# A change to a kernel

A Trainium2 kernel in raw Bass. Each change is traced through the code before it is run; then its result is given, and at the end why.

## The inputs

The reference program's inputs, by name, type and shape:

~~~text
x: float32 [16, 64, 512]
ctx_1024: float32 [16, 1601, 512]
L0_xattn_Wq1: float32 [512, 512]
L0_xattn_Wk1: float32 [512, 512]
L0_xattn_Wv1: float32 [512, 512]
L0_xattn_Wq2: float32 [512, 512]
L0_xattn_Wk2: float32 [512, 512]
L0_xattn_Wv2: float32 [512, 512]
L0_xattn_fc1_w: float32 [512, 512]
L0_xattn_fc1_b: float32 [512]
L0_xattn_fc2_w: float32 [512, 512]
L0_xattn_fc2_b: float32 [512]
L0_xattn_ln1_g: float32 [512]
L0_xattn_ln1_b: float32 [512]
L0_xattn_ln2_g: float32 [512]
L0_xattn_ln2_b: float32 [512]
L0_xattn_ln3_g: float32 [512]
L0_xattn_ln3_b: float32 [512]
L0_attn_W_in: float32 [1536, 512]
L0_attn_conv_w: float32 [768, 4]
L0_attn_conv_b: float32 [768]
L0_attn_W_gates: float32 [1536, 768]
L0_attn_b_gates: float32 [1536]
L0_attn_forget_base: float32 [768]
L0_attn_W_out: float32 [512, 768]
L0_ffn_gate_w: float32 [8, 512]
L0_ffn_gate_proj_w: float32 [8, 1024, 512]
L0_ffn_up_proj_w: float32 [8, 1024, 512]
L0_ffn_down_proj_w: float32 [8, 512, 1024]
~~~

## The kernel

This version passes the check below. Parts that the changes do not touch are left out, as marked.

~~~python
from contextlib import ExitStack
import concourse.bass as bass
from concourse import mybir
from concourse.alu_op_type import AluOpType as ALU
ACT = mybir.ActivationFunctionType
AX_X = mybir.AxisListType.X
F32 = mybir.dt.float32
U32 = mybir.dt.uint32
F32R = mybir.dt.float32r
I16 = mybir.dt.int16
P = 128
B, S, D = 16, 64, 512
T = B * S
NT = T // P
DC = D // P
SK = 1601
KT = SK // P
TAIL = SK - KT * P
KH = KT // 2
KA = KH * P + TAIL
HID = 768
HC = HID // P
NE, TOPK, FF = 8, 2, 1024
FC = FF // P
CAP = int(1.25 * T / NE)
SLOTS = TOPK * CAP
NS = -(-SLOTS // P)
RING, AHEAD = 4, 3
LAST = SLOTS - (NS - 1) * P
TRASH = NE * SLOTS
EPS = 1e-5
SCALE = float((D // 16) ** -0.5)
NEG = -1e38
FLOOR = -5e37
NATS = 3
PIECES = ((0, 512, 512), (512, KA - 512, KH * P - 512))
GROUPS = (((0, 1, 2, 3), 0), ((4, 5, KT), 512), ((6, 7, 8, 9), KA), ((10, 11), KA + 512))
ATANH_TERMS = 9
def dense_groups():
    g = [("m1", c) for c in range(DC)]
    g += [("t0", i) for i in range(NT)]
    g += [("gt", c, h) for h in range(2) for c in range(DC)]
    g += [("e", h) for h in range(2)]
    g += [("v", i) for i in range(NT)]
    g += [("len", h) for h in range(2)]
    g += [("m2", c) for c in range(DC)]
    g += [("pt", i) for i in range(NT)]
    g += [("z", i) for i in range(NT)]
    g += [("t1", i) for i in range(NT)]
    g += [("q", c, h) for h in range(2) for c in range(DC)]
    g += [("z2", i) for i in range(NT)]
    g += [("t2", i) for i in range(NT)]
    g += [("f1", c, h) for h in range(2) for c in range(DC)]
    g += [("f2", i) for i in range(NT)]
    g += [("t4", i) for i in range(NT)]
    g += [("xh", c, h) for c in range(HC) for h in range(2)]
    g += [("ga", c, h) for c in range(HC) for h in range(2)]
    g += [("fg", c, h) for c in range(HC) for h in range(2)]
    g += [("ig", c, h) for h in range(2) for c in range(HC)]
    g += [("wo", i) for i in range(NT)]
    g += [("t5", i) for i in range(NT)]
    g += [("lg",), ("rk",)]
    return g
def perceiver_program(nc, a, out):
    with ExitStack() as ctx:
        def sb(name, shape, dt=F32):
            return ctx.enter_context(nc.sbuf_tensor(name, shape, dt))
        def sem(name):
            return ctx.enter_context(nc.semaphore(name))
        ps = ctx.enter_context(nc.psum_tensor("ps", [P, 8, 512], F32))
# ... lines 71 to 73 left out
        def bank(*g):
            return ps[:, group_at[g][0], :]
        def wait_bank_free(pe, *g):
            k, use = group_at[g]
            if use:
                pe.wait_ge(evacuated[k], use)
        def wait_filled(eng, *g):
            eng.wait_ge(filled[group_at[g][0]], group_at[g][1] + 1)
        def wait_evacuated(eng, *g):
            eng.wait_ge(evacuated[group_at[g][0]], group_at[g][1] + 1)
        def signals_filled(ins, *g):
            ins.then_inc(filled[group_at[g][0]], 1)
        def signals_evacuated(ins, *g):
            ins.then_inc(evacuated[group_at[g][0]], 1)
        BIG = 39016
        base = -(-nc.sbuf_base // 32) * 32
        big = sb("big", [P, BIG])
        xr = sb("xr", [P, NT, D])
        hr = sb("hr", [P, NT, D])
        ident = sb("ident", [P, P])
# ... lines 94 to 131 left out
        s_work = sb("s_work", [P, 2, 12])
        def at(off, *shape):
            n = 1
            for x in shape:
                n *= x
            assert off + n <= BIG, (off, shape)
            v = big[:, off:off + n]
            if len(shape) == 2:
                v = v.rearrange("p (a b) -> p a b", b=shape[1])
            return v
        def rounded(name, off, *shape):
            n = 1
            for x in shape:
                n *= x
            assert off + n <= BIG, (off, shape)
            return nc.alloc_sbuf_tensor_at(name, [P, *shape], F32R, offset=base + 4 * off)
        HT = 34920
        hT = at(HT, DC, T)
        wq1T, wk1T, m1 = at(6656, DC, D), at(8704, DC, D), at(10752, DC, D)
        wq2T, wk2T, gT = at(12800, DC, D), at(14848, DC, D), at(27712, DC, T)
        wv1, sP, m2, vv = at(31808, DC, D), at(33856, NT, P), at(21504, DC, D), at(17408, NT, D)
        ne, pad, sT = at(6656, NT, P), at(7680, NT, P), at(8704, NT, P)
        own, cmask, kidx_self, sel = (at(16896 + k * P, P) for k in range(4))
        zeros = at(23552, D)
        CW = (KT + 1) * D
        nat = [at(o, KT + 1, D) for o in (0, CW, 17408)]
        qT = at(13312, DC, T)
        cTd = [at(24064 + j * 2 * SK, 2, SK) for j in range(2)]
        cTp = at(30468, 2, SK)
        es, kpad = at(33670, KA + 1), at(34504, KA + 1)
        pts, osb = at(35338, KH + 1, P), at(36234, D)
        wv2 = at(CW, DC, D)
        fc1, fc2, f1T = at(CW + 2048, DC, D), at(CW + 4096, DC, D), at(17408, DC, T)
        wout, wga, win, alp = at(0, HC, D), at(4096, HC, 2 * HID), at(27712, DC, 2 * HID), at(27712, HC, T)
        xhc, gel = at(13312, HC, T), at(19456, HC, T)
        bet = [at(o, T) for o in (25600, 26624, 33856, HT, HT + 1024, HT + 2048)]
        hflat = hr[:].rearrange("p i d -> p (i d)")
        raw = [hflat[:, j * T:(j + 1) * T] for j in range(2)]
        sgi = [hflat[:, 2 * T + j * 512:2 * T + (j + 1) * 512] for j in range(2)]
        UW = (2 * DC) * P + D
        wraw = [at(4096 + j * UW, UW) for j in range(RING)]
        wsplit = [[rounded(f"w{j}{part}", 13312 + (2 * j + part) * UW, UW) for part in range(2)] for j in range(RING)]
        sg = [at(25600 + j * SLOTS, SLOTS) for j in range(2)]
        hid = [at(26240 + j * SLOTS, SLOTS) for j in range(2)]
        hsplit = [rounded(f"hsplit{j}", 26880 + j * 2 * SLOTS, 2 * SLOTS) for j in range(2)]
        xsplit = [[rounded(f"x{j}{part}", 28800 + (2 * j + part) * DC * SLOTS, DC, SLOTS) for part in range(2)]
                  for j in range(2)]
        yg = [at(33920 + j * 2 * D, TOPK, D) for j in range(4)]
        ytail = at(38016, D)
        ye = [at(j * NS * D, NS, D) for j in range(2)]
        xe = [hflat[:, j * NS * D:(j + 1) * NS * D].rearrange("p (s d) -> p s d", d=D) for j in range(2)]
        xs = nc.dram_tensor("xs", (TRASH + TOPK * T, D), F32, kind="Internal").ap()
        ys = nc.dram_tensor("ys", (TRASH, D), F32, kind="Internal").ap()
        x_in = [sem(f"x_in{j}") for j in range(4)]
        consts_in, lnw_in, wq1_in, wq2_in, wv1_in = map(sem, ("consts_in", "lnw_in", "wq1_in", "wq2_in", "wv1_in"))
        wv2_in, fc_in, win_in, wga_in, wout_in = map(sem, ("wv2_in", "fc_in", "win_in", "wga_in", "wout_in"))
        zero_set, xs_zeroed, consts_set = sem("zero_set"), sem("xs_zeroed"), sem("consts_set")
        ln_stats, ln_mv, ln_veps, ln_rstd, ln_norm, ln_gain, ln_out = map(
            sem, ("ln_stats", "ln_mv", "ln_veps", "ln_rstd", "ln_norm", "ln_gain", "ln_out"))
        res_sum, res_half = sem("res_sum"), sem("res_half")
        sa_step, sa_cnt, sa_shift, sa_exp, sa_prob = map(sem, ("sa_step", "sa_cnt", "sa_shift", "sa_exp", "sa_prob"))
        nat_in = [sem(f"nat_in{k}") for k in range(NATS)]
        ct_in = [sem(f"ct_in{j}") for j in range(2)]
        ct_done = [sem(f"ct_done{s}") for s in range(2)]
        ct_evac = [sem(f"ct_evac{s}") for s in range(2)]
        pad_cleared, e_done, cnt_done, misc_done, misc_read = map(
            sem, ("pad_cleared", "e_done", "cnt_done", "misc_done", "misc_read"))
        len_step, shifted, bias_done, exp_done = map(sem, ("len_step", "shifted", "bias_done", "exp_done"))
        st_step, gap_done, factor_done, norm_done = map(sem, ("st_step", "gap_done", "factor_done", "norm_done"))
        pt_done = [sem(f"pt_done{s}") for s in range(2)]
        pt_evac = [sem(f"pt_evac{s}") for s in range(2)]
        pv_done, o_copied, o_done, o_evac = map(sem, ("pv_done", "o_copied", "o_done", "o_evac"))
        conv_step, conv_done, lac_step, lac_done = map(sem, ("conv_step", "conv_done", "lac_step", "lac_done"))
        alpha_done, square_done, alpha_reset, beta_done = map(sem, ("alpha_done", "square_done", "alpha_reset", "beta_done"))
# ... lines 206 to 217 left out
        LAC_STEPS = 2 + 3 + 2 + 2 * (ATANH_TERMS - 2) + 4
        block = ctx.enter_context(nc.Block())
        @block.sync
        def _(sp):
            def load(dst, src, signal):
                sp.dma_start(dst, src).then_inc(signal, 16)
            def weights(dst, src, signal):
                load(dst, src.rearrange("(c p) n -> p c n", p=P), signal)
# ... lines 226 to 229 left out
            for j in range(1, 4):
                load(xr[:, 2 * j:2 * j + 2, :], x_rows[:, 2 * j:2 * j + 2, :], x_in[j])
            for t, name in ((ident[:], "ident"), (own, "own"), (cmask, "cmask"), (kidx_self, "kidx_self"),
                            (sel, "sel"), (tri[:], "tri"), (ones[:], "ones"), (convw[:], "convw"), (fc1b[:], "fc1b"),
                            (convb[:], "convb"), (bgate[:], "bgate"), (fbase[:], "fbase"), (gwT[:], "gwT"),
                            (slot_at[:], "slot_at"), (eidx[:], "eidx"), (kidx[:], "kidx"),
                            (first_rows[:], "first_rows"), (swap[:], "swap"), (fold[:], "fold")):
                load(t, a[name], consts_in)
            weights(wv1, a["wv1"], wv1_in)
            weights(wq2T, a["wq2T"], wq2_in)
            weights(wk2T, a["wk2T"], wq2_in)
            load(lnw[:], a["lnw"].partition_broadcast(P), lnw_in)
            def load_context(n):
                k = n % NATS
                load(nat[k][:, 0:KT, :], a["ctx"][n, 0:KT * P, :].rearrange("(p k) d -> p k d", k=KT), nat_in[k])
                load(nat[k][0:TAIL, KT, :], a["ctx"][n, KT * P:SK, :], nat_in[k])
            def load_columns(n):
                load(cTd[n % 2], a["ctxT"][n], ct_in[n % 2])
            load_context(0)
            load_columns(0)
            for h in range(2):
                for c in range(DC):
                    wait_evacuated(sp, "q", c, h)
            sp.wait_ge(xs_zeroed, 16)
            load_context(1)
            load_columns(1)
            load_context(2)
            sp.wait_ge(e_done, 1)
            load_columns(2)
            for n in range(B - 3):
                sp.wait_ge(e_done, n + 2)
                load_columns(n + 3)
                sp.wait_ge(pv_done, n + 1)
                load_context(n + 3)
            sp.wait_ge(pv_done, B - 2)
            weights(wv2, a["wv2"], wv2_in)
            weights(fc1, a["fc1_w"], fc_in)
            weights(fc2, a["fc2_w"], fc_in)
            sp.wait_ge(pv_done, B)
            weights(win, a["w_inT"], win_in)
            weights(wout, a["w_outT"], wout_in)
            for i in range(NT):
                wait_filled(sp, "f2", i)
            weights(wga, a["w_gatesT"], wga_in)
            def load_unit(n, f, first=False):
                if not first:
                    sp.wait_ge(w_low, n * FC + (f - RING + 1))
                load(wraw[f % RING], a["w_units"][bass.ds(n * FC + f, 1), :, :].rearrange("o p w -> (o p) w"),
                     w_in[f % RING])
            def load_rows(n, j):
                rows = xs[bass.ds(n * SLOTS, SLOTS), :]
                load(xe[j][:, 0:NS - 1, :], rows[0:(NS - 1) * P, :].rearrange("(s p) d -> p s d", p=P), xe_in[j])
                load(xe[j][0:LAST, NS - 1, :], rows[(NS - 1) * P:SLOTS, :], xe_in[j])
            for c in range(HC):
                for h in range(2):
                    wait_filled(sp, "ig", c, h)
            for f in range(RING):
                load_unit(0, f, first=True)
            for i in range(NT):
                wait_filled(sp, "wo", i)
            sp.wait_ge(scattered, 16 * NT * TOPK)
            load_rows(0, 0)
            load_rows(1, 1)
            for f in range(RING, FC):
                load_unit(0, f)
            def expert_loads(n, j, last=False):
                for f in range(FC):
                    load_unit(n, f)
                    if f == 0 and not last:
                        sp.wait_ge(xt_done, n * NS)
                        load_rows(n + 1, 1 - j)
            with sp.Fori(0, NE // 2 - 1) as i:
# ... lines 302 to 305 left out
            for i in range(NT):
                sp.wait_ge(out_ready, i + 1)
                sp.dma_start(out_rows[:, i, :], xr[:, i, :]).then_inc(out_done, 16)
            sp.wait_ge(out_done, 16 * NT)
        @block.tensor
        def _(pe):
            def product(g, cols, pairs):
                wait_bank_free(pe, *g)
                for k, (lhsT, rhs) in enumerate(pairs):
                    mm = nc.tensor.matmul(bank(*g)[:, 0:cols], lhsT, rhs, start=(k == 0), stop=(k == len(pairs) - 1))
                signals_filled(mm, *g)
            def transpose_rows(g, rows):
                wait_bank_free(pe, *g)
                for c in range(DC):
                    mm = nc.tensor.transpose(bank(*g)[:, c * P:(c + 1) * P], rows[:, c * P:(c + 1) * P], ident[:])
                signals_filled(mm, *g)
            def tok(i):
                return slice(i * P, (i + 1) * P)
            def half(h):
                return slice(h * 512, (h + 1) * 512)
            pe.wait_ge(wq1_in, 32)
# ... lines 327 to 369 left out
                wait_evacuated(pe, "m2", c)
            for h in range(2):
                for i in range(4 * h, 4 * h + 4):
                    wait_evacuated(pe, "t1", i)
                for c in range(DC):
                    product(("q", c, h), 512, [(m2[:, d, tok(c)], hT[:, d, half(h)]) for d in range(DC)])
            for h in range(2):
                for c in range(DC):
                    wait_evacuated(pe, "q", c, h)
            def transpose_context(n):
                k = n % NATS
                pe.wait_ge(nat_in[k], 32 * (n // NATS + 1))
                for g, (tiles, _) in enumerate(GROUPS):
                    for side in range(2):
                        if 4 * n + g:
                            pe.wait_ge(ct_evac[side], 4 * n + g)
                        d = slice((2 + side) * P, (3 + side) * P)
                        for q, t in enumerate(tiles):
                            m = P if t < KT else TAIL
                            mm = nc.tensor.transpose(ps[:, side, q * P:q * P + m], nat[k][0:m, t, d], ident[0:m, 0:m])
                        mm.then_inc(ct_done[side], 1)
            def scores(n):
                pe.wait_ge(ct_in[n % 2], 16 * (n // 2 + 1))
                for side in range(2):
                    pe.wait_ge(ct_evac[side], 4 * n + 4)
                if n:
                    pe.wait_ge(shifted, n)
                else:
                    pe.wait_ge(pad_cleared, 1)
                for piece, (lo, *widths) in enumerate(PIECES):
                    for d in range(DC):
                        cT = cTd[n % 2] if d < 2 else cTp
                        for half in range(2):
                            col, w = half * KA + lo, widths[half]
                            mm = nc.tensor.matmul(ps[half * S:half * S + S, 2 + piece, 0:w], qT[:, d, n * S:(n + 1) * S],
                                                  cT[:, d % 2, col:col + w], start=(d == 0), stop=(d == DC - 1))
                mm.then_inc(e_done, 1)
            def transpose_probabilities(n):
                pe.wait_ge(exp_done, n + 1)
                for t in range(KH + 1):
                    m = P if t < KH else TAIL
                    mm = nc.tensor.transpose(ps[0:m, 4 + t // 4, (t % 4) * P:(t % 4 + 1) * P],
                                             es[:, t * P:t * P + m], ident[:])
                    if t == 3:
                        mm.then_inc(pt_done[0], 1)
                mm.then_inc(pt_done[1], 1)
            def values(n):
                k = n % NATS
                pe.wait_ge(pt_evac[0], n + 1)
                pe.wait_ge(pt_evac[1], 2 * n + 2)
                if n:
                    pe.wait_ge(o_copied, n)
                for t in range(KH):
                    for half in range(2):
                        mm = nc.tensor.matmul(ps[half * S:half * S + S, 6, :], pts[:, t, half * S:half * S + S],
                                              nat[k][:, half * KH + t, :], start=(t == 0), stop=(half == 1 and t == KH - 1))
                mm = nc.tensor.matmul(ps[0:S, 6, :], pts[0:TAIL, KH, 0:S], nat[k][0:TAIL, KT, :], start=False, stop=True)
                mm.then_inc(pv_done, 1)
            def transpose_output(n):
                pe.wait_ge(o_copied, n + 1)
                pe.wait_ge(misc_read, n + 2)
                for d in range(DC):
                    mm = nc.tensor.matmul(ps[:, 7, d * S:(d + 1) * S], osb[:, d * P:(d + 1) * P], fold[:],
                                          start=True, stop=True)
                mm.then_inc(o_done, 1)
            def exchange(n):
                if n >= 2:
                    pe.wait_ge(o_evac, n - 1)
                if n:
                    pe.wait_ge(misc_read, n)
                    mm = nc.tensor.matmul(ps[:, 7, 260:262], swap[:], s_stat[:, (n - 1) % 2, 0:2], start=True, stop=True)
                if n < B:
                    pe.wait_ge(cnt_done, n + 1)
                    mm = nc.tensor.matmul(ps[:, 7, 262:263], first_rows[:], s_cnt[:, n % 2:n % 2 + 1], start=True, stop=True)
                mm.then_inc(misc_done, 1)
            transpose_context(0)
            for n in range(B + 1):
                if n < B:
                    scores(n)
                if n:
                    transpose_probabilities(n - 1)
                if n >= 2:
                    transpose_output(n - 2)
                if n + 1 < B:
                    transpose_context(n + 1)
                exchange(n)
                if n:
                    values(n - 1)
            transpose_output(B - 1)
            pe.wait_ge(wv2_in, 16)
            pe.wait_ge(o_evac, B)
            for i in range(NT):
                product(("z2", i), 512, [(qT[:, d, tok(i)], wv2[:, d, :]) for d in range(DC)])
            for i in range(NT):
                pe.wait_ge(ln_out, NT + i + 1)
# ... lines 465 to 510 left out
            W = TOPK * NE
# ... lines 512 to 517 left out
            def slots(s):
                return P if s < NS - 1 else LAST
            def transpose_slots(n, j, s, first=False):
                if s == 0:
                    pe.wait_ge(xe_in[j], n["half"] * 32 + 32)
                if not (first and s == 0):
                    pe.wait_ge(xt_low, n["n"] * NS + s)
# ... lines 525 to 531 left out
                mm.then_inc(xt_done, 1)
            def gate_up(n, j, f, first=False):
                pe.wait_ge(w_low, n["n"] * FC + (f + 1))
                if f == 0:
# ... lines 536 to 538 left out
                for part in range(2):
# ... lines 540 to 545 left out
                    mm.then_inc(gu_done, 1)
            def down(n, f, first=False):
                pe.wait_ge(hid_low, n["n"] * (2 * FC) + (2 * f + 2))
                h, wh, wl = hsplit[f % 2], wsplit[f % RING][0][:, 2 * DC * P:UW], wsplit[f % RING][1][:, 2 * DC * P:UW]
# ... lines 550 to 558 left out
                mm.then_inc(down_done, 1)
            def expert(n, j, nxt, first=False, last=False):
                for f in range(FC):
                    if f < FC - 1:
                        gate_up(n, j, f + 1, first)
                    elif not last:
                        gate_up(nxt, 1 - j, 0)
                    down(n, f, first)
                    if f in (1, 3, 4) and not last:
                        transpose_slots(nxt, 1 - j, (f - 1 + 1) // 2)
            def nth(n, half):
                return {"n": n, "half": half}
            wait_evacuated(pe, "rk")
# ... lines 572 to 580 left out
        def _(act):
            def copy_out(dst, src_bank, g):
                wait_filled(act, *g)
                signals_evacuated(nc.scalar.copy(dst, src_bank), *g)
            def transposed_out(name, i):
                copy_out(hT[:, :, i * P:(i + 1) * P], bank(name, i).rearrange("p (c t) -> p c t", t=P), (name, i))
# ... lines 587 to 597 left out
            for h in range(2):
                act.wait_ge(sa_shift, h + 1)
                hs = slice(4 * h, 4 * h + 4)
                nc.scalar.activation(sP[:, hs, :], sP[:, hs, :], ACT.Exp, scale=SCALE).then_inc(sa_exp, 1)
            for c in range(2, DC):
                copy_out(m2[:, c, :], bank("m2", c), ("m2", c))
            for i in range(NT):
                copy_out(sT[:, i, :], bank("pt", i)[:, 0:P], ("pt", i))
            for i in range(NT):
                transposed_out("t1", i)
            for h in range(2):
                for c in range(DC):
                    copy_out(qT[:, c, h * 512:(h + 1) * 512], bank("q", c, h), ("q", c, h))
            def columns_out(n):
                for g, (tiles, col) in enumerate(GROUPS):
                    w = sum(P if t < KT else TAIL for t in tiles)
                    act.wait_ge(ct_done[0], 4 * n + g + 1)
                    nc.scalar.copy(cTp[:, 0, col:col + w], ps[:, 0, 0:w]).then_inc(ct_evac[0], 1)
            def probabilities_out(n):
                act.wait_ge(pt_done[1], n + 1)
                nc.scalar.copy(pts[:, 4:KH, :], ps[:, 5, 0:2 * P].rearrange("p (t q) -> p t q", q=P)).then_inc(pt_evac[1], 1)
                nc.scalar.copy(pts[0:TAIL, KH, :], ps[0:TAIL, 5, 2 * P:3 * P]).then_inc(pt_evac[1], 1)
            def output_out(n):
                act.wait_ge(o_done, n + 1)
                nc.scalar.copy(qT[:, :, n * S:(n + 1) * S],
                               ps[:, 7, 0:DC * S].rearrange("p (c q) -> p c q", q=S)).then_inc(o_evac, 1)
            def probabilities(n):
                j = n % 2
                act.wait_ge(bias_done, n + 1)
                nc.scalar.activation(es[:, 0:KA], es[:, 0:KA], ACT.Exp, bias=s_work[:, j, 0:1], scale=SCALE,
                                     accum_out=s_stat[:, j, 1:2]).then_inc(exp_done, 1)
            def factors(n):
                j = n % 2
                act.wait_ge(gap_done, n + 1)
                nc.scalar.activation(s_work[:, j, 4:6], s_work[:, j, 2:4], ACT.Exp, scale=SCALE).then_inc(factor_done, 1)
            def output_copy(n):
                j = n % 2
                act.wait_ge(norm_done, n + 1)
                act.wait_ge(pv_done, n + 1)
                nc.scalar.activation(osb, ps[:, 6, :], ACT.Copy, scale=s_work[:, j, 10:11]).then_inc(o_copied, 1)
            columns_out(0)
            for n in range(B + 1):
                if n:
                    probabilities_out(n - 1)
                if n >= 2:
                    output_out(n - 2)
                if n + 1 < B:
                    columns_out(n + 1)
                if n < B:
                    probabilities(n)
                if n:
                    factors(n - 1)
                    output_copy(n - 1)
            output_out(B - 1)
            for i in range(NT):
                transposed_out("t2", i)
            for h in range(2):
                for c in range(DC):
                    wait_filled(act, "f1", c, h)
                    signals_evacuated(nc.scalar.activation(f1T[:, c, h * 512:(h + 1) * 512], bank("f1", c, h),
                                                           ACT.Relu, bias=fc1b[:, c:c + 1]), "f1", c, h)
            act.wait_ge(lac_step, 2)
# ... lines 660 to 696 left out
            nc.scalar.activation(lg[:], lg[:], ACT.Exp).then_inc(rt_exp, 1)
            def split_high(n, f, first=False):
                act.wait_ge(w_in[f % RING], n * (16 * FC // RING) + (16 * (f // RING) + 16))
                if not first:
                    act.wait_ge(down_done, n * FC + (f - RING + 1))
                nc.scalar.copy(wsplit[f % RING][0][:], wraw[f % RING]).then_inc(w_high, 1)
            def slots_out(n, j, s):
                m = P if s < NS - 1 else LAST
                act.wait_ge(xt_done, n * NS + (s + 1))
                nc.scalar.copy(xsplit[j][0][:, :, s * P:s * P + m],
                               ps[:, 7, 0:DC * m].rearrange("p (c m) -> p c m", m=m)).then_inc(xt_high, 1)
            def tail_out(n, first=False):
                act.wait_ge(down_done, n * FC + FC)
                if not first:
                    act.wait_ge(y_evac, n * NS)
                nc.scalar.copy(ytail[0:LAST, :], ps[LAST:P, 4 + NS - 1, :]).then_inc(tail_high, 1)
            def expert(n, j, first=False, last=False, second=False):
                for f in range(FC):
                    act.wait_ge(gu_done, n * (2 * FC) + (2 * f + 1))
                    if not (first and f < 2):
                        act.wait_ge(hid_done, n * FC + (f - 1))
                    nc.scalar.activation(sg[f % 2], ps[:, f % 2, 0:SLOTS], ACT.Silu).then_inc(silu_done, 1)
                    act.wait_ge(hid_done, n * FC + (f + 1))
                    if not (first and f < 2):
                        act.wait_ge(down_done, n * FC + (f - 1))
                    nc.scalar.copy(hsplit[f % 2][:, 0:SLOTS], hid[f % 2]).then_inc(hid_high, 1)
                    if f == 0 and not first:
                        tail_out(n - 1, second)
# ... lines 725 to 743 left out
        def _(dve):
            V = nc.vector
            def norm_stats(L, i, src):
                n = L * NT + i + 1
                V.bn_stats(stats[:, i, :], src).then_inc(ln_stats, 1)
                dve.wait_ge(ln_stats, n)
                V.bn_aggr(mv[:, i, :], stats[:, i, :]).then_inc(ln_mv, 1)
            def norm_apply(L, i, src):
                dve.wait_ge(ln_rstd, L * NT + i + 1)
                V.tensor_scalar(hr[:, i, :], src, mv[:, i, 0:1], rstd[:, i:i + 1],
                                ALU.subtract, ALU.mult).then_inc(ln_norm, 1)
            def bc(col):
                return col.unsqueeze(2).to_broadcast([P, 4, P])
            def mask4(m):
                return m.unsqueeze(1).to_broadcast([P, 4, P])
# ... lines 759 to 767 left out
            def chained(ins):
                steps[0] += 1
                ins.then_inc(sa_step, 1)
                dve.wait_ge(sa_step, steps[0])
# ... lines 772 to 797 left out
            def residual(name, i, into):
                wait_filled(dve, name, i)
                ins = V.tensor_tensor(into, into, bank(name, i), ALU.add)
                signals_evacuated(ins, name, i)
                wait_evacuated(dve, name, i)
            for i in range(NT):
                residual("z", i, hr[:, i, :])
                norm_stats(1, i, hr[:, i, :])
                if i:
                    norm_apply(1, i - 1, hr[:, i - 1, :])
            norm_apply(1, NT - 1, hr[:, NT - 1, :])
            for h in range(2):
                for c in range(DC):
                    wait_evacuated(dve, "q", c, h)
            V.memset(ps[S:P, 3, PIECES[1][2]:PIECES[1][1]], 0.0).then_inc(pad_cleared, 1)
            e_cols = ps[:, 2:4, :].rearrange("p b k -> p (b k)")[:, 0:KA]
            def columns_out(n):
                for g, (tiles, col) in enumerate(GROUPS):
                    w = sum(P if t < KT else TAIL for t in tiles)
                    dve.wait_ge(ct_done[1], 4 * n + g + 1)
                    V.tensor_copy(cTp[:, 1, col:col + w], ps[:, 1, 0:w]).then_inc(ct_evac[1], 1)
            def count_keys(n):
                dve.wait_ge(e_done, n + 1)
                V.tensor_scalar(kpad[:, 0:KA], e_cols, 0.0, None, ALU.not_equal,
                                ALU.add, accum_out=s_cnt[:, n % 2:n % 2 + 1]).then_inc(cnt_done, 1)
            def probabilities_out(n):
                dve.wait_ge(pt_done[0], n + 1)
                V.tensor_copy(pts[:, 0:4, :], ps[:, 4, :].rearrange("p (t q) -> p t q", q=P)).then_inc(pt_evac[0], 1)
            def exchanged(n):
                dve.wait_ge(misc_done, n + 1)
                lo, hi = (0 if n else 2), (3 if n < B else 2)
                V.tensor_copy(s_stat[:, (n + 1) % 2, 2 + lo:2 + hi], ps[:, 7, 260 + lo:260 + hi]).then_inc(misc_read, 1)
                dve.wait_ge(misc_read, n + 1)
            def shift(n):
                j = n % 2
                length, c = s_stat[:, (n + 1) % 2, 4:5], s_work
                V.reciprocal(c[:, j, 11:12], length).then_inc(len_step, 1)
                V.tensor_scalar(kpad[:, 0:KA], kidx[:, 0:KA], length, NEG, ALU.is_ge, ALU.mult).then_inc(len_step, 1)
                dve.wait_ge(len_step, 3 * n + 2)
                V.tensor_tensor(c[:, j, 11:12], c[:, j, 11:12], length, ALU.mult).then_inc(len_step, 1)
                if n:
                    dve.wait_ge(pt_done[1], n)
                V.tensor_tensor_reduce(es[:, 0:KA], e_cols, kpad[:, 0:KA], 1.0, FLOOR, ALU.add, ALU.max,
                                       s_stat[:, j, 0:1]).then_inc(shifted, 1)
                dve.wait_ge(shifted, n + 1)
                V.tensor_scalar(c[:, j, 0:1], s_stat[:, j, 0:1], -SCALE, None, ALU.mult).then_inc(bias_done, 1)
# ... lines 844 to 851 left out
                V.tensor_tensor(c[:, j, 6:8], c[:, j, 4:6], sums, ALU.mult).then_inc(st_step, 1)
                dve.wait_ge(st_step, 4 * n + 2)
                V.tensor_tensor(c[:, j, 8:9], c[:, j, 6:7], c[:, j, 7:8], ALU.add).then_inc(st_step, 1)
                dve.wait_ge(st_step, 4 * n + 3)
                V.reciprocal(c[:, j, 9:10], c[:, j, 8:9]).then_inc(st_step, 1)
                dve.wait_ge(st_step, 4 * n + 4)
                dve.wait_ge(len_step, 3 * n + 3)
                V.scalar_tensor_tensor(c[:, j, 10:11], c[:, j, 9:10], c[:, j, 11:12], c[:, j, 4:5],
                                       ALU.mult, ALU.mult).then_inc(norm_done, 1)
            columns_out(0)
            for n in range(B + 1):
                if n:
                    probabilities_out(n - 1)
                if n < B:
                    count_keys(n)
                if n + 1 < B:
                    columns_out(n + 1)
                exchanged(n)
                if n < B:
                    shift(n)
                if n:
                    normaliser(n - 1)
            dve.wait_ge(lnw_in, 16)
            for i in range(NT):
                residual("z2", i, hr[:, i, :])
                norm_stats(2, i, hr[:, i, :])
# ... lines 878 to 881 left out
            def lac_chained(ins):
                lsteps[0] += 1
                ins.then_inc(lac_step, 1)
                dve.wait_ge(lac_step, lsteps[0])
# ... lines 886 to 921 left out
            for c in range(HC):
# ... lines 923 to 928 left out
                for k in range(3):
                    back = 3 - k
                    dve.wait_ge(conv_step, 3 * c + k + 1)
                    V.scalar_tensor_tensor(dst[:, :, back:S], src[:, :, 0:S - back], convw[:, c, k:k + 1],
                                           dst[:, :, back:S], ALU.mult, ALU.add)\
                        .then_inc(conv_step if k < 2 else conv_done, 1)
            for c in range(HC):
                dve.wait_ge(alpha_done, c + 1)
# ... lines 937 to 961 left out
            def rt_chained(ins):
                rsteps[0] += 1
                ins.then_inc(rt_step, 1)
                dve.wait_ge(rt_step, rsteps[0])
            def over_e(col, n=NT):
                return col.unsqueeze(2).to_broadcast([P, n, NE])
            wait_filled(dve, "lg")
# ... lines 969 to 1003 left out
            V.tensor_copy(gath[:], rt[:, 6, :]).then_inc(idx_done, 1)
            def split_low(n, f, first=False):
                dve.wait_ge(w_high, n * FC + (f + 1))
                V.tensor_tensor(wsplit[f % RING][1][:], wraw[f % RING], wsplit[f % RING][0][:].bitcast(F32),
                                ALU.subtract).then_inc(w_low, 1)
            def slots_low(n, j, s):
                m = P if s < NS - 1 else LAST
                dve.wait_ge(xt_high, n * NS + (s + 1))
                V.tensor_tensor(xsplit[j][1][:, :, s * P:s * P + m], ps[:, 7, 0:DC * m].rearrange("p (c m) -> p c m", m=m),
                                xsplit[j][0][:, :, s * P:s * P + m].bitcast(F32), ALU.subtract).then_inc(xt_low, 1)
            def results_out(n, j, half):
                dve.wait_ge(down_done, n * FC + FC)
                if half is not None:
                    dve.wait_ge(y_out[j], half * 32)
                for s in range(NS - 1):
                    V.tensor_copy(ye[j][:, s, :], ps[:, 4 + s, :]).then_inc(y_evac, 1)
                dve.wait_ge(tail_high, n + 1)
                V.tensor_tensor(ye[j][0:LAST, NS - 1, :], ps[0:LAST, 4 + NS - 1, :], ytail[0:LAST, :],
                                ALU.add).then_inc(y_evac, 1)
            def expert(n, j, half=None, first=False, last=False):
                for f in range(FC):
                    dve.wait_ge(gu_done, n * (2 * FC) + (2 * f + 2))
                    dve.wait_ge(silu_done, n * FC + (f + 1))
                    if not (first and f < 2):
                        dve.wait_ge(hid_low, n * (2 * FC) + (2 * f - 2))
                    V.tensor_tensor(hid[f % 2], sg[f % 2], ps[:, 2 + f % 2, 0:SLOTS], ALU.mult).then_inc(hid_done, 1)
                    dve.wait_ge(hid_high, n * FC + (f + 1))
                    h = hsplit[f % 2]
# ... lines 1032 to 1052 left out
            for i in range(NT):
                dve.wait_ge(yg_in[i % 4], 32 * (i // 4 + 1))
                for k in range(TOPK):
                    V.scalar_tensor_tensor(xr[:, i, :], yg[i % 4][:, k, :], rt[:, 1, TOPK * i + k:TOPK * i + k + 1],
                                           xr[:, i, :], ALU.mult, ALU.add).then_inc(mix_step if k == 0 else out_ready, 1)
                    if k == 0:
                        dve.wait_ge(mix_step, i + 1)
        @block.gpsimd
        def _(pool):
            G = nc.gpsimd
# ... lines 1063 to 1066 left out
            pool.dma_start(xs[0:TRASH, :].rearrange("(r p) d -> p r d", p=P),
                           zeros.unsqueeze(1).to_broadcast([P, TRASH // P, D])).then_inc(xs_zeroed, 16)
            pool.wait_ge(consts_set, 2)
            def norm_scale(L, i):
                n = L * NT + i + 1
                pool.wait_ge(ln_mv, n)
                G.tensor_scalar(veps[:, i:i + 1], mv[:, i, 1:2], EPS, None, ALU.add).then_inc(ln_veps, 1)
                pool.wait_ge(ln_veps, n)
                G.tensor_tensor(rstd[:, i:i + 1], veps[:, i:i + 1], consts[:, 0:1], ALU.pow).then_inc(ln_rstd, 1)
            def gain_and_bias(L, i):
                w = 2 * (L - 1)
                pool.wait_ge(ln_norm, L * NT + i + 1)
                G.tensor_tensor(hr[:, i, :], hr[:, i, :], lnw[:, w, :], ALU.mult).then_inc(ln_gain, 1)
                pool.wait_ge(ln_gain, (L - 1) * NT + i + 1)
                G.tensor_tensor(hr[:, i, :], hr[:, i, :], lnw[:, w + 1, :], ALU.add).then_inc(ln_out, 1)
            def norms(L, gained):
                for i in range(NT):
                    norm_scale(L, i)
                    if gained and i:
                        gain_and_bias(L, i - 1)
                if gained:
                    gain_and_bias(L, NT - 1)
# ... lines 1089 to 1096 left out
            pool.wait_ge(ln_norm, 6 * NT)
            pool.wait_ge(xs_zeroed, 16)
            for i in range(NT):
                for k in range(TOPK):
                    G.indirect_dma_start(xs, bass.IndirectOffsetOnAxis(scat[:, TOPK * i + k:TOPK * i + k + 1], 0),
                                         hr[:, i, :], None).then_inc(scattered, 16)
            def store(n, j):
                pool.wait_ge(y_evac, n * NS + NS)
                rows = ys[bass.ds(n * SLOTS, SLOTS), :]
                pool.dma_start(rows[0:(NS - 1) * P, :].rearrange("(s p) d -> p s d", p=P),
                               ye[j][:, 0:NS - 1, :]).then_inc(y_out[j], 16)
                pool.dma_start(rows[(NS - 1) * P:SLOTS, :], ye[j][0:LAST, NS - 1, :]).then_inc(y_out[j], 16)
# ... lines 1109 to 1120 left out
_OUT = "out"
def kernel(**inputs):
# ... lines 1123 to 1127 left out
    def cols(w, n):
        return np.ascontiguousarray(w.reshape(n, P).T)
# ... lines 1130 to 1138 left out
    columns = np.concatenate([keys_a, keys_b])
    arrays = {
# ... lines 1141 to 1148 left out
        "bgate": cols(v["L0_attn_b_gates"], 2 * HC), "fbase": cols(v["L0_attn_forget_base"], HC),
        "gwT": v["L0_ffn_gate_w"].T.reshape(DC, P, NE).transpose(1, 0, 2),
        "w_units": np.concatenate(
            [w.reshape(NE, FC, P, DC, P).transpose(0, 1, 4, 3, 2).reshape(NE * FC, P, DC * P)
             for w in (v["L0_ffn_gate_proj_w"], v["L0_ffn_up_proj_w"])]
            + [v["L0_ffn_down_proj_w"].transpose(0, 2, 1).reshape(NE * FC, P, D)], axis=2),
        "ident": np.eye(P, dtype=f), "own": same.astype(f),
        "cmask": np.where(same & (keys <= rows), f(0), f(NEG)), "kidx_self": np.broadcast_to(keys % S, (P, P)).astype(f),
        "sel": (rows == (keys // S) * S).astype(f), "tri": (rows <= keys).astype(f), "ones": np.ones((P, P), f),
        "slot_at": np.stack([np.broadcast_to(CAP * k_of - 1, (P, NT, TOPK)), TRASH + T * k_of + t_of], 1)
        .reshape(P, 2, NT * TOPK).astype(f),
        "eidx": np.broadcast_to(np.arange(NE), (P, NT * TOPK, NE)).astype(f),
        "kidx": np.repeat(kidx, S, axis=0).astype(np.int16),
        "ctxT": v["ctx_1024"][:, columns, 0:2 * P].reshape(B, SK, 2, P).transpose(0, 3, 2, 1).reshape(B, P, 2 * SK),
        "first_rows": np.broadcast_to(rows % S == 0, (P, P)).astype(f), "swap": (rows == (keys + S) % P).astype(f),
        "fold": (rows % S == np.arange(S)[None, :]).astype(f),
    }
    arrays = {k: np.ascontiguousarray(x) for k, x in arrays.items()}
    nc = bacc.Bacc("TRN2", target_bir_lowering=False, num_devices=1)
    a = {k: nc.dram_tensor("in_" + k, x.shape, mybir.dt.from_np(x.dtype), kind="ExternalInput").ap() for k, x in arrays.items()}
    out = nc.dram_tensor(_OUT, (T, D), F32, kind="ExternalOutput").ap()
    perceiver_program(nc, a, out)
    r = run(nc, [{"in_" + k: x for k, x in arrays.items()}], core_ids=[0])
    return r.results[0][_OUT].reshape(B, S, D)
~~~

## The check

Each version is built for the chip and then run in the instruction-level simulator with its race detector on. The run must end, and the outputs must be finite and agree with the reference within bounds. A version can fail by a data race, a semaphore race, a deadlock, NaN or inf, wrong values, a read of memory that it has not written, or a refusal by the build. The simulator fills memory that was never written with NaN and refuses most reads of bytes that still belong to an earlier tile.

## Change 1, to the kernel above

~~~diff
--- before.py
+++ after.py
@@ -32,9 +32,7 @@
 SCALE = float((D // 16) ** -0.5)
 NEG = -1e38
 FLOOR = -5e37
-NATS = 3
 PIECES = ((0, 512, 512), (512, KA - 512, KH * P - 512))
-GROUPS = (((0, 1, 2, 3), 0), ((4, 5, KT), 512), ((6, 7, 8, 9), KA), ((10, 11), KA + 512))
 ATANH_TERMS = 9
 def dense_groups():
     g = [("m1", c) for c in range(DC)]
@@ -154,14 +152,13 @@
         own, cmask, kidx_self, sel = (at(16896 + k * P, P) for k in range(4))
         zeros = at(23552, D)
         CW = (KT + 1) * D
-        nat = [at(o, KT + 1, D) for o in (0, CW, 17408)]
+        nat = [at(j * CW, KT + 1, D) for j in range(2)]
         qT = at(13312, DC, T)
-        cTd = [at(24064 + j * 2 * SK, 2, SK) for j in range(2)]
-        cTp = at(30468, 2, SK)
+        cT = [at(o, DC, SK) for o in (23812, 17408)]
         es, kpad = at(33670, KA + 1), at(34504, KA + 1)
         pts, osb = at(35338, KH + 1, P), at(36234, D)
-        wv2 = at(CW, DC, D)
-        fc1, fc2, f1T = at(CW + 2048, DC, D), at(CW + 4096, DC, D), at(17408, DC, T)
+        wv2 = at(17408, DC, D)
+        fc1, fc2, f1T = at(19456, DC, D), at(21504, DC, D), at(23552, DC, T)
         wout, wga, win, alp = at(0, HC, D), at(4096, HC, 2 * HID), at(27712, DC, 2 * HID), at(27712, HC, T)
         xhc, gel = at(13312, HC, T), at(19456, HC, T)
         bet = [at(o, T) for o in (25600, 26624, 33856, HT, HT + 1024, HT + 2048)]
@@ -190,10 +187,8 @@
             sem, ("ln_stats", "ln_mv", "ln_veps", "ln_rstd", "ln_norm", "ln_gain", "ln_out"))
         res_sum, res_half = sem("res_sum"), sem("res_half")
         sa_step, sa_cnt, sa_shift, sa_exp, sa_prob = map(sem, ("sa_step", "sa_cnt", "sa_shift", "sa_exp", "sa_prob"))
-        nat_in = [sem(f"nat_in{k}") for k in range(NATS)]
+        nat_in = [sem(f"nat_in{j}") for j in range(2)]
         ct_in = [sem(f"ct_in{j}") for j in range(2)]
-        ct_done = [sem(f"ct_done{s}") for s in range(2)]
-        ct_evac = [sem(f"ct_evac{s}") for s in range(2)]
         pad_cleared, e_done, cnt_done, misc_done, misc_read = map(
             sem, ("pad_cleared", "e_done", "cnt_done", "misc_done", "misc_read"))
         len_step, shifted, bias_done, exp_done = map(sem, ("len_step", "shifted", "bias_done", "exp_done"))
@@ -240,28 +235,27 @@
             weights(wk2T, a["wk2T"], wq2_in)
             load(lnw[:], a["lnw"].partition_broadcast(P), lnw_in)
             def load_context(n):
-                k = n % NATS
-                load(nat[k][:, 0:KT, :], a["ctx"][n, 0:KT * P, :].rearrange("(p k) d -> p k d", k=KT), nat_in[k])
-                load(nat[k][0:TAIL, KT, :], a["ctx"][n, KT * P:SK, :], nat_in[k])
+                j = n % 2
+                load(nat[j][:, 0:KT, :], a["ctx"][n, 0:KT * P, :].rearrange("(p k) d -> p k d", k=KT), nat_in[j])
+                load(nat[j][0:TAIL, KT, :], a["ctx"][n, KT * P:SK, :], nat_in[j])
             def load_columns(n):
-                load(cTd[n % 2], a["ctxT"][n], ct_in[n % 2])
+                load(cT[n % 2], a["ctxT"][n].rearrange("p (c k) -> p c k", c=DC), ct_in[n % 2])
             load_context(0)
+            for h in range(2):
+                wait_filled(sp, "e", h)
+            sp.wait_ge(xs_zeroed, 16)
             load_columns(0)
             for h in range(2):
                 for c in range(DC):
                     wait_evacuated(sp, "q", c, h)
-            sp.wait_ge(xs_zeroed, 16)
+            load_columns(1)
             load_context(1)
-            load_columns(1)
-            load_context(2)
-            sp.wait_ge(e_done, 1)
-            load_columns(2)
-            for n in range(B - 3):
-                sp.wait_ge(e_done, n + 2)
-                load_columns(n + 3)
+            for n in range(B - 2):
+                sp.wait_ge(e_done, n + 1)
+                load_columns(n + 2)
                 sp.wait_ge(pv_done, n + 1)
-                load_context(n + 3)
-            sp.wait_ge(pv_done, B - 2)
+                load_context(n + 2)
+            sp.wait_ge(e_done, B)
             weights(wv2, a["wv2"], wv2_in)
             weights(fc1, a["fc1_w"], fc_in)
             weights(fc2, a["fc2_w"], fc_in)
@@ -376,33 +370,18 @@
             for h in range(2):
                 for c in range(DC):
                     wait_evacuated(pe, "q", c, h)
-            def transpose_context(n):
-                k = n % NATS
-                pe.wait_ge(nat_in[k], 32 * (n // NATS + 1))
-                for g, (tiles, _) in enumerate(GROUPS):
-                    for side in range(2):
-                        if 4 * n + g:
-                            pe.wait_ge(ct_evac[side], 4 * n + g)
-                        d = slice((2 + side) * P, (3 + side) * P)
-                        for q, t in enumerate(tiles):
-                            m = P if t < KT else TAIL
-                            mm = nc.tensor.transpose(ps[:, side, q * P:q * P + m], nat[k][0:m, t, d], ident[0:m, 0:m])
-                        mm.then_inc(ct_done[side], 1)
             def scores(n):
                 pe.wait_ge(ct_in[n % 2], 16 * (n // 2 + 1))
-                for side in range(2):
-                    pe.wait_ge(ct_evac[side], 4 * n + 4)
                 if n:
                     pe.wait_ge(shifted, n)
                 else:
                     pe.wait_ge(pad_cleared, 1)
                 for piece, (lo, *widths) in enumerate(PIECES):
                     for d in range(DC):
-                        cT = cTd[n % 2] if d < 2 else cTp
                         for half in range(2):
                             col, w = half * KA + lo, widths[half]
                             mm = nc.tensor.matmul(ps[half * S:half * S + S, 2 + piece, 0:w], qT[:, d, n * S:(n + 1) * S],
-                                                  cT[:, d % 2, col:col + w], start=(d == 0), stop=(d == DC - 1))
+                                                  cT[n % 2][:, d, col:col + w], start=(d == 0), stop=(d == DC - 1))
                 mm.then_inc(e_done, 1)
             def transpose_probabilities(n):
                 pe.wait_ge(exp_done, n + 1)
@@ -414,7 +393,8 @@
                         mm.then_inc(pt_done[0], 1)
                 mm.then_inc(pt_done[1], 1)
             def values(n):
-                k = n % NATS
+                j = n % 2
+                pe.wait_ge(nat_in[j], 32 * (n // 2 + 1))
                 pe.wait_ge(pt_evac[0], n + 1)
                 pe.wait_ge(pt_evac[1], 2 * n + 2)
                 if n:
@@ -422,8 +402,8 @@
                 for t in range(KH):
                     for half in range(2):
                         mm = nc.tensor.matmul(ps[half * S:half * S + S, 6, :], pts[:, t, half * S:half * S + S],
-                                              nat[k][:, half * KH + t, :], start=(t == 0), stop=(half == 1 and t == KH - 1))
-                mm = nc.tensor.matmul(ps[0:S, 6, :], pts[0:TAIL, KH, 0:S], nat[k][0:TAIL, KT, :], start=False, stop=True)
+                                              nat[j][:, half * KH + t, :], start=(t == 0), stop=(half == 1 and t == KH - 1))
+                mm = nc.tensor.matmul(ps[0:S, 6, :], pts[0:TAIL, KH, 0:S], nat[j][0:TAIL, KT, :], start=False, stop=True)
                 mm.then_inc(pv_done, 1)
             def transpose_output(n):
                 pe.wait_ge(o_copied, n + 1)
@@ -442,7 +422,6 @@
                     pe.wait_ge(cnt_done, n + 1)
                     mm = nc.tensor.matmul(ps[:, 7, 262:263], first_rows[:], s_cnt[:, n % 2:n % 2 + 1], start=True, stop=True)
                 mm.then_inc(misc_done, 1)
-            transpose_context(0)
             for n in range(B + 1):
                 if n < B:
                     scores(n)
@@ -450,8 +429,6 @@
                     transpose_probabilities(n - 1)
                 if n >= 2:
                     transpose_output(n - 2)
-                if n + 1 < B:
-                    transpose_context(n + 1)
                 exchange(n)
                 if n:
                     values(n - 1)
@@ -608,11 +585,6 @@
             for h in range(2):
                 for c in range(DC):
                     copy_out(qT[:, c, h * 512:(h + 1) * 512], bank("q", c, h), ("q", c, h))
-            def columns_out(n):
-                for g, (tiles, col) in enumerate(GROUPS):
-                    w = sum(P if t < KT else TAIL for t in tiles)
-                    act.wait_ge(ct_done[0], 4 * n + g + 1)
-                    nc.scalar.copy(cTp[:, 0, col:col + w], ps[:, 0, 0:w]).then_inc(ct_evac[0], 1)
             def probabilities_out(n):
                 act.wait_ge(pt_done[1], n + 1)
                 nc.scalar.copy(pts[:, 4:KH, :], ps[:, 5, 0:2 * P].rearrange("p (t q) -> p t q", q=P)).then_inc(pt_evac[1], 1)
@@ -635,14 +607,11 @@
                 act.wait_ge(norm_done, n + 1)
                 act.wait_ge(pv_done, n + 1)
                 nc.scalar.activation(osb, ps[:, 6, :], ACT.Copy, scale=s_work[:, j, 10:11]).then_inc(o_copied, 1)
-            columns_out(0)
             for n in range(B + 1):
                 if n:
                     probabilities_out(n - 1)
                 if n >= 2:
                     output_out(n - 2)
-                if n + 1 < B:
-                    columns_out(n + 1)
                 if n < B:
                     probabilities(n)
                 if n:
@@ -811,11 +780,6 @@
                     wait_evacuated(dve, "q", c, h)
             V.memset(ps[S:P, 3, PIECES[1][2]:PIECES[1][1]], 0.0).then_inc(pad_cleared, 1)
             e_cols = ps[:, 2:4, :].rearrange("p b k -> p (b k)")[:, 0:KA]
-            def columns_out(n):
-                for g, (tiles, col) in enumerate(GROUPS):
-                    w = sum(P if t < KT else TAIL for t in tiles)
-                    dve.wait_ge(ct_done[1], 4 * n + g + 1)
-                    V.tensor_copy(cTp[:, 1, col:col + w], ps[:, 1, 0:w]).then_inc(ct_evac[1], 1)
             def count_keys(n):
                 dve.wait_ge(e_done, n + 1)
                 V.tensor_scalar(kpad[:, 0:KA], e_cols, 0.0, None, ALU.not_equal,
@@ -858,14 +822,11 @@
                 dve.wait_ge(len_step, 3 * n + 3)
                 V.scalar_tensor_tensor(c[:, j, 10:11], c[:, j, 9:10], c[:, j, 11:12], c[:, j, 4:5],
                                        ALU.mult, ALU.mult).then_inc(norm_done, 1)
-            columns_out(0)
             for n in range(B + 1):
                 if n:
                     probabilities_out(n - 1)
                 if n < B:
                     count_keys(n)
-                if n + 1 < B:
-                    columns_out(n + 1)
                 exchanged(n)
                 if n < B:
                     shift(n)
@@ -1159,7 +1120,7 @@
         .reshape(P, 2, NT * TOPK).astype(f),
         "eidx": np.broadcast_to(np.arange(NE), (P, NT * TOPK, NE)).astype(f),
         "kidx": np.repeat(kidx, S, axis=0).astype(np.int16),
-        "ctxT": v["ctx_1024"][:, columns, 0:2 * P].reshape(B, SK, 2, P).transpose(0, 3, 2, 1).reshape(B, P, 2 * SK),
+        "ctxT": v["ctx_1024"][:, columns, :].reshape(B, SK, DC, P).transpose(0, 3, 2, 1).reshape(B, P, DC * SK),
         "first_rows": np.broadcast_to(rows % S == 0, (P, P)).astype(f), "swap": (rows == (keys + S) % P).astype(f),
         "fold": (rows % S == np.arange(S)[None, :]).astype(f),
     }
~~~

### Trace

**Step 1. The diff in order.**
- `NATS` and `GROUPS` go.
- `nat` drops from three buffers to two, at words 0 and 6656 of `big`.
- `cTd` and `cTp` become `cT`, two `[DC, SK]` buffers at 23812 and 17408.
- `wv2`, `fc1`, `fc2`, `f1T` move to 17408, 19456, 21504, 23552.
- `nat_in` has two semaphores. `ct_done` and `ct_evac` go.
- SP: load order, waits and ring depth change. `wv2`, `fc1`, `fc2` now follow `e_done >= B`.
- PE: `transpose_context` goes (banks 0 and 1), `scores` reads `cT`, and `values` waits on `nat_in`.
- ACT and DVE: `columns_out` goes.
- Host: `ctxT` carries all four 128-feature chunks.

**Step 2. Address map.** CW = 13*512 = 6656, so `nat` covers 0..6656 and 6656..13312. `qT` is 13312..17408. DC*SK = 6404, so `cT[1]` is 17408..23812 and `cT[0]` is 23812..30216. `es` starts at 33670. The loop buffers are disjoint and inside 39016 words.

**Step 3. Does `load_columns(0)` overwrite live data?** 23812..30216 meets `zeros` (23552..24064) and `gT` (27712..31808), but not `wv1` (31808 up), `m2` (ending 23552) or `vv` (ending 21504). The `zeros` reader is the pool DMA, which signals `xs_zeroed`. `sp.wait_ge(xs_zeroed, 16)` now stands before this load, and 16 is that DMA's full count. `gT` is the operand its name ties to the "e" groups. `wait_filled(sp, "e", h)` for both halves precedes the load. The "gt" groups come earlier in `dense_groups`, and matmuls complete in program order. The PE lines of this phase are left out, but the printed order of groups shows no later stage named for `gT`: `q` uses `m2` and `hT`. The new wait covers exactly the new overlap.

**Step 4. Could the earlier SP waits block the start?** All constants, `wq2T`, `wk2T`, `wv1`, `lnw` and context 0 are issued before SP waits for "e". Nothing issued after it (columns or later weights) feeds "e". No cycle.

**Step 5. `load_columns(1)` and `load_context(1)`.** `cT[1]` covers `vv`, `m2` and 260 words of `zeros`. The load follows the evacuation of every `q` group. `q` reads `m2`, and the "z" groups precede `q` on the PE, so their reads are complete as well. `zeros` is free by `xs_zeroed`. `nat[1]` covers `wq1T`, `wk1T`, `m1`, `ne`, `pad`, `sT` and 512 words of `wq2T`; all serve stages before `q`, and the load still follows the same waits.

**Step 6. Column ring by numbers.** Loop trip n = 0 waits `e_done >= 1`, set by the last matmul of `scores(0)`, and refills `cT[0]` with columns 2. `scores(2)` waits `ct_in[0] >= 32`. A middle trip, n = 7, waits 8 and refills `cT[1]` with columns 9; `scores(9)` waits 16*5 = 80, and loads 1, 3, 5, 7, 9 give 80. The last trip, n = 13, waits 14 and loads columns 15; `scores(15)` waits 128, from eight loads. Can two loads share one semaphore in flight? `scores(n)` waited on the previous load before it raised `e_done`, so only one is outstanding.

**Step 7. Context ring.** The removed `transpose_context` held the only `nat_in` wait. `values(n)` now has `pe.wait_ge(nat_in[j], 32 * (n // 2 + 1))`. Each context adds 32 through two DMAs. Trip 0 waits `pv_done >= 1`, then loads context 2 into `nat[0]`; `values(2)` waits 64. Trip 13 waits 14 and loads context 15, and `values(15)` waits 256 from eight pairs. Each refill follows the last reader of that buffer, and the preceding pair was fully awaited.

**Step 8. Do the removed `ct_evac` waits leave PSUM exposed?** They guarded banks 0, 1 and `cTp`, which the loop no longer uses. Banks 2 and 3 keep `shifted >= n`, after the DVE's count and shift reads; the first trip keeps `pad_cleared`. Bank 6 keeps `o_copied`. In bank 7, `exchange(n)` waits `o_evac >= n-1` and `misc_read >= n`, and `transpose_output(n-2)` waits `misc_read >= n`. Banks 4 and 5 are rewritten only after `values`, which waited for both `pt_evac`.

**Step 9. Did `columns_out` on DVE separate dependent instructions?** It stood between `count_keys(n)` and `exchanged(n)`. `count_keys` writes `kpad` and `s_cnt`; `exchanged` waits `misc_done >= n+1`, which PE raises only after `cnt_done >= n+1`. The later write of `kpad` in `shift` is therefore ordered. For `es`, `shift(n)` waits `pt_done[1] >= n`. On ACT, `pts` is rewritten after `pt_done[1]`, which follows the previous `values` on the PE.

**Step 10. Deadlock in the loop.** Trip 1: PE `scores(1)` needs columns 1 and `shifted` 1, then `exp_done` 1, then `exchange(1)` needs `misc_read` 1 and `cnt_done` 2, all supplied without `values(0)`. `values(0)` needs both `pt_evac` semaphores, issued at the head of the ACT and DVE trips. For `scores(n+1)`, SP needs only `pv_done` n-1 and `e_done` n, both from earlier PE trips. In trip 16 `exchange(16)` needs `misc_read` 16, and the final `transpose_output(15)` needs `misc_read` 17, given by `exchanged(16)`. `normaliser` is partly left out and is not touched. No cycle appears.

**Step 11. Moved weights.** `wv2`, `fc1`, `fc2` fill 17408..23552, inside `cT[1]`, last read by `scores(15)`. `sp.wait_ge(e_done, B)` closes this. `win` (27712..33856) now meets the end of `cT[0]` and still meets `es`; SP has passed `e_done` 16 and `pv_done` 16. `f1T` (23552..27648) stops short of `win`, and ACT writes it only after an "f1" fill, long after the PE's last score.

**Step 12. Do later buffers hit the moved ones?** `xhc` (13312..19456) meets `wv2`, read by "z2". `gel` (19456..25600) meets `fc1`, `fc2` and part of `f1T`; `bet[0]` and `bet[1]` (25600..27648) meet the rest. Their readers "f1" and "f2" precede "xh", "ga" and "fg" on the PE. The writers' lines are partly left out, but the printed DVE line waits `alpha_done` before the beta stage, and the data come from those later groups. `wga` keeps its wait on "f2".

**Step 13. Host layout and operands.** `(B,SK,4,128).transpose(0,3,2,1)` gives `[B,128,4,SK]`; the device view `p (c k) -> p c k` agrees, and `qT[:, d]` pairs with chunk d. The same `columns` order already served chunks 0 and 1, and the old `GROUPS` offsets 0, 512, 833, 1345 fill that order. A partition row is 25616 bytes, contiguous. The fp32 matmul widths stay at most 512, within one bank.

**Step 14. Weighing.** No fault was met. The riskiest new access is `load_columns(0)` over `gT` and `zeros`, closed by `wait_filled(sp, "e", h)` and `sp.wait_ge(xs_zeroed, 16)`. Residual doubt sits in left-out readers of `gT` and writers of `bet`. The forecast is a pass.

Verdict before the run: it passes the check (chance of passing: 91 in 100).

### Result

The version passed the check. It also gave the right result on a Trainium2 chip.

## Why change 1 passed

A near version failed with a data race:

~~~text
RaceCondition: Single-core race (core 0)
WRITE(big) without proper synchronization with prior op READ(big) that updates xs_zeroed to 16, but this WRITE only waited on xs_zeroed >= 0. Both are SDMA packets (numbered per (queue, engine) ring, over the whole run, in the order their producers registered them): prior is packets on SWDGE queue 0 (qPoolDynamic) engines 0,1,2,3,4,5,6,7,8,9,10,11,12,13,14,15 (#0 on engine 0); current is packets on HWDGE queue of SP (qSPDynamicHW) engines 0,1,2,3,4,5,6,7,8,9,10,11,12,13,14,15 (#31 on engine 0): different DMA queues, and nothing but a waited semaphore orders packets across queues. Remedy: wait  [cut]
[cut]
~~~

From that version to this one:

~~~diff
--- before.py
+++ after.py
@@ -244,9 +244,9 @@
             for h in range(2):
                 wait_filled(sp, "e", h)
+            sp.wait_ge(xs_zeroed, 16)
             load_columns(0)
             for h in range(2):
                 for c in range(DC):
                     wait_evacuated(sp, "q", c, h)
-            sp.wait_ge(xs_zeroed, 16)
             load_columns(1)
             load_context(1)
~~~

The version passes because each new overlap in `big` follows a wait that covers its last reader. The riskiest is the first column load. `cT[0]` is words 23812 to 30216. It shares 252 words with `zeros` (23552 to 24064) and runs into `gT` (27712 to 31808). In the kernel before the change `cTd[0]` began at 24064, exactly where `zeros` ends, so the load needed no wait for that buffer. The `xs_zeroed` wait there came before `load_context(1)` and `load_context(2)`; the latter fills `nat[2]`, which does cover `zeros`.

The pool queue's DMA reads `zeros` to clear `xs` and raises `xs_zeroed` by 16. Now `sp.wait_ge(xs_zeroed, 16)` stands before `load_columns(0)`. In the near version it stood after that load. The message reports just this: a WRITE to `big` from the SP queue against a READ on `qPoolDynamic`, where the WRITE had "only waited on xs_zeroed >= 0". It does not name the load, but `load_columns(0)` is the only load that has the wait before it in one version and not in the other.

The rule is in the message and in the Trainium skill's page on DMA: across queues, only a waited completion semaphore orders DMAs, and 16 is the full count. `wait_filled(sp, "e", h)` guards `gT`.

The trace in hindsight. The forecast was right. Step 3 decided it: it found the overlap of `load_columns(0)` with `zeros` and closed it with the `xs_zeroed` wait, the very line whose later position raced in the near version. The recounted addresses, ring counts (80, 128, 64, 256) and overlap sizes hold. 

Steps 3, 5 and 12 rested partly on left-out lines: the readers of `gT`, the early readers of the `nat[1]` region and the writers of `bet`. Step 10 left `normaliser` aside. The result settles these doubts for the checker, and the reported chip run gave the right values. The near version on a chip: not run.

To carry over. When SBUF buffers are moved so that a DMA load lands on the source of a DMA on another queue, compute the overlap in words and check that a wait for that reader's full completion count stands before the first load that touches it, rather than before a later one.
